# Gated cross-attention block followed by an int8-quantised gated feed-forward

A Trainium2 kernel in raw Bass, and a series of changes to it. Each change is traced through the code, then its result is given.

The kernel normalises `x`, projects queries, keys and values, and splits queries and keys into three bf16 parts that go through DRAM into `QS` and `KS`. For each query block and group of four heads, the tensor engine first runs `max_chunk` products for the row maxima, then `qk` and `pv`, with `act` taking exponentials from a three-bank score ring. After the gated residual it normalises again, rounds activations to integers, transposes them and runs the gate, up and down projections with weights that are rounded to integers as well. Each engine has its own instruction stream in one block, and the buffers are fixed SBUF tensors plus the eight-bank `PS`. Only explicit semaphore counts order the engines and the DMAs against each other.

## The inputs

The reference program's inputs, by name, type and shape:

~~~text
x: float32 [1, 2048, 256]
ctx_768: float32 [1, 1601, 192]
g_xattn: float32 [1]
g_ffn: float32 [1]
L0_xattn_Wq: float32 [256, 256]
L0_xattn_bq: float32 [256]
L0_xattn_Wk: float32 [256, 192]
L0_xattn_bk: float32 [256]
L0_xattn_Wv: float32 [256, 192]
L0_xattn_bv: float32 [256]
L0_xattn_Wo: float32 [256, 256]
L0_xattn_bo: float32 [256]
L0_ffn_clip_x: float32 [1]
L0_ffn_clip_down: float32 [1]
L0_ffn_w_gate: float32 [704, 256]
L0_ffn_w_up: float32 [704, 256]
L0_ffn_w_down: float32 [256, 704]
~~~

## The kernel

This version passes the check below. Parts that the changes do not touch are left out, as marked.

~~~python
from contextlib import ExitStack
import numpy as np
import concourse.bass as bass
from concourse import mybir
F32 = mybir.dt.float32
BF16 = mybir.dt.bfloat16
ALU = mybir.AluOpType
ACT = mybir.ActivationFunctionType
AX = mybir.AxisListType
I32 = mybir.dt.int32
RMAX = bass.bass_isa.ReduceOp.max
P = 128
NQ, D = 2048, 256
NK, DC = 1601, 192
HEADS, HD = 16, 16
SCALE = 1.0 / float(np.sqrt(HD))
FF = 704
EPS = 1e-5
QMAX = 127.0
MAGIC = 1.5 * 2.0 ** 23
TOK = NQ // P
QB = 512
NB = NQ // QB
GH = 4
NG = HEADS // GH
KT = -(-NK // P)
KLAST = NK - (KT - 1) * P
TERMS = 6
SHIFT = TERMS * HD
QROWS = SHIFT + 3
K_PART = [2, 1, 0, 1, 0, 0]
Q_RUNS = [3, 2, 1]
PSLOTS = 4
ROOT_GUESS = 1597463007.0
WARM, WARM_LOAD, WARM_X, WARM_H = 14, 54, 44, 48
LAG = 2
PRING = 4
HALVES = D // P
CC = DC // 2
KCH = [(0, 401), (401, 400), (801, 400), (1201, 400)]
IT = -(-FF // P)
ILAST = FF - (IT - 1) * P
QT = QB // P
TILES = GH * QT
MAIN = NK // 512
TAIL0 = MAIN * 512
CHUNKS = [([i], r) for i in range(TILES) for r in range(MAIN)]
CHUNKS += [(list(range(a, b)), MAIN) for a, b in ((0, 6), (6, 11), (11, TILES))]
NCH = len(CHUNKS)
EARLY = 24
SOON = 7
MXR, SCR = 4, 3
def chunk_plan():
    plan = []
    for s in range(KT):
        who, s, n, total, first = (1, s, SOON, NCH - EARLY, EARLY) if s < SOON else (2, s - SOON, KT - SOON, EARLY, 0)
        plan.append([(who, first + c) for c in range(total * s // n, total * (s + 1) // n)])
    return plan
PLAN = chunk_plan()
def extra_plan():
    plan = {}
    for t in range(12):
        plan.setdefault((2, SOON + t) if t < KT - SOON else (3, t - KT + SOON), []).append(("o", t))
    for k in range(8 + 6):
        plan.setdefault((3, 4 + 8 * k // 14), []).append(("w", k))
    plan[3, 11].append(("d", 0))
    plan[3, KT - 1] = [("p", q) for q in range(4)]
    return plan
EXTRA = extra_plan()
EXTRAS = [e for at in sorted(EXTRA) for e in EXTRA[at]]
LASTP = EXTRAS.index(("p", 0))
def score_bank(g, i):
    return (i + g) % SCR
def score_back(g, i):
    return {0: 1, 1: 4, 2: 4}.get(i, SCR) if g == 0 else SCR
def rows(kt):
    return P if kt < KT - 1 else KLAST
def irows(i):
    return P if i < IT - 1 else ILAST
def build(nc, x, ctxT, WqT, WkT, WvT, WoP, bq, bk, bv, bo, wg, wu, wd, g_x, g_f, clip_x, clip_d, out):
    with ExitStack() as ctx:
        sb = lambda name, shape, dt=F32: ctx.enter_context(nc.sbuf_tensor(name, shape, dt))
        sem = lambda name: ctx.enter_context(nc.semaphore(name))
        x_sb = sb("x_sb", [P, TOK, D])
        KSf = sb("KSf", [P, HEADS * NK // 2])
        KS = KSf[:, :].bitcast(BF16).rearrange("p (h n) -> p h n", h=HEADS)
        QS = sb("QS", [P, NG, GH, QB], BF16)
        V = sb("V", [P, KT, HEADS, 2 * HD])
        probs = sb("probs", [P, PRING, GH, QB])
        big = sb("big", [P, 4 * NQ])
        OT = big[:, 0:2 * NQ].rearrange("p (a n) -> p a n", a=2)
# ... lines 92 to 105 left out
        U = sb("U", [P, 2, QB])
        UT = sb("UT", [P, QB])
        rs = sb("rs", [P, QB // 32])
        R = sb("R", [P, QB])
        stats = sb("stats", [P, TOK, 6])
        mv = sb("mv", [P, TOK, 2])
        std = sb("std", [P, TOK])
        root = sb("root", [P, 3, TOK])
        far = sb("far", [P, 3, TOK])
        rstd = sb("rstd", [P, TOK])
        eps_sb = sb("eps_sb", [P, 1])
        magic = sb("magic", [P, 1])
        unmagic = sb("unmagic", [P, 1])
        scal = sb("scal", [P, 24])
        w_f = xn[:, 0:IT, :]
        wint = xn[:].rearrange("p t d -> p (t d)")[:, IT * D:IT * D + 3 * IT * D // 2].bitcast(BF16).rearrange(
            "p (w i d) -> p w i d", w=3, i=IT)
        wsc = sb("wsc", [P, 3, IT])
        winv = sb("winv", [P, 3, IT])
        PS = ctx.enter_context(nc.psum_tensor("PS", [P, 8, 512], F32))
# ... lines 126 to 152 left out
        q_scr = nc.dram_tensor("q_scr", [HEADS, 3, HD, NQ], BF16, kind="Internal").ap()
        k_scr = nc.dram_tensor("k_scr", [3, HEADS, HD, NK], BF16, kind="Internal").ap()
        m_scr = nc.dram_tensor("m_scr", [3, GH * QB], BF16, kind="Internal").ap()
        x_in = [sem(f"x_in{i}") for i in range(4)]
        ctx_in, wk_in, wq_in, bq_in, wv_in = (sem("ctx_in"), sem("wk_in"), sem("wq_in"), sem("bq_in"), sem("wv_in"))
        wo_in, small_in = (sem("wo_in"), sem("small_in"))
        consts = sem("consts")
        stat_ch, st2, far_ch, u_ch, nm_ch = (sem("stat_ch"), sem("st2"), sem("far_ch"), sem("u_ch"), sem("nm_ch"))
        var_ready, std_ready, rstd_ready, xn_ready = (sem("var_ready"), sem("std_ready"), sem("rstd_ready"), sem("xn_ready"))
        mm_done, evac = (sem("mm_done"), sem("evac"))
        parts_out = [sem(f"parts_out{i}") for i in range(PSLOTS)]
        res_done, mid_cast, parts_done = (sem("res_done"), sem("mid_cast"), sem("parts_done"))
        k_in = [sem(f"k_in{i}") for i in range(NG)]
        q_in = [sem(f"q_in{i}") for i in range(NG)]
        ones_in = sem("ones_in")
        mx_scores, mx_reduced, nparts_ready, m_out, shift_in = (sem("mx_scores"), sem("mx_reduced"), sem("nparts_ready"), sem("m_out"), sem("shift_in"))
        scores, exp_done, probs_free = (sem("scores"), sem("exp_done"), sem("probs_free"))
        u_ready, r_ready, u_free, odd_moved, odd_free = (sem("u_ready"), sem("r_ready"), sem("u_free"), sem("odd_moved"), sem("odd_free"))
        tanh_ready, sig_ready, bias_ch, bias_done = (sem("tanh_ready"), sem("sig_ready"), sem("bias_ch"), sem("bias_done"))
        wload, wmax, wq_ch, wint_ready, diag_ready = (sem("wload"), sem("wmax"), sem("wq_ch"), sem("wint_ready"), sem("diag_ready"))
        extra_mm, extra_done = (sem("extra_mm"), sem("extra_done"))
        o_mm, x2_ready, var2, std2, xn2_ready = (sem("o_mm"), sem("x2_ready"), sem("var2"), sem("std2"), sem("xn2_ready"))
        scales_ready = sem("scales_ready")
        amax_ready, amax_all, sc_ready, f_u, f_xq = (sem("amax_ready"), sem("amax_all"), sem("sc_ready"), sem("f_u"), sem("f_xq"))
        tr_mm, turned_act, turned_dve = (sem("tr_mm"), sem("turned_act"), sem("turned_dve"))
        gu_mm, silu_ready, up_ready, h_pool, h_ready = (sem("gu_mm"), sem("silu_ready"), sem("up_ready"), sem("h_pool"), sem("h_ready"))
        table_in = sem("table_in")
        hmax_ready, hmax_all, sch_ready, hu_ready, hp_ready = (sem("hmax_ready"), sem("hmax_all"), sem("sch_ready"), sem("hu_ready"), sem("hp_ready"))
        hl_ready, hq_ready = (sem("hl_ready"), sem("hq_ready"))
        d_mm, y_tmp, y_ready, y_last, stored = (sem("d_mm"), sem("y_tmp"), sem("y_ready"), sem("y_last"), sem("stored"))
        START = [("k", 0, 0), ("t", 0, 0), ("t", 1, 0), ("k", 0, 1), ("q", 0, 0), ("k", 0, 2), ("k", 0, 3)]
        FIRST = len(START)
        LATER = [("q", 1, 0)] + [("k", 1, c) for c in range(4)]
        for n in range(1, NB):
            LATER += [("t", 0, n), ("t", 1, n), ("q", 0, n), ("q", 1, n)]
        VALUES = [("v", kt, 0) for kt in range(KT)]
        START += LATER + VALUES
        SB = 4
        HOST = 5
        at = {e: i for i, e in enumerate(START)}
        PARTED = [e for e in START if e[0] in "kq"]
# ... lines 194 to 196 left out
        LENT, LOWERED = 3, 2
        OWN = 2
        POOLED = [k for k in range(NB * IT - 2) if k % 3 != 2]
        pooled = lambda k: sum(i <= k for i in POOLED)
        direct = lambda k: k + 1 - pooled(k)
        def tile_read(eng, k):
            if k in POOLED:
                eng.wait_ge(up_ready, pooled(k))
            else:
                eng.wait_ge(h_ready, direct(k))
        def tile_formed(eng, k):
            if k in POOLED:
                eng.wait_ge(h_pool, pooled(k))
            else:
                eng.wait_ge(h_ready, direct(k))
# ... lines 212 to 214 left out
        def _(sp):
            for n in range(4):
                if n == 1:
                    sp.dma_start(ctxa[:, :], ctxT[0:CC, :]).then_inc(ctx_in, 16)
                    sp.dma_start(ctxb[0:CC, :], ctxT[CC:DC, :]).then_inc(ctx_in, 16)
                    sp.dma_start(wq_sb[:, :, :], WqT.rearrange("(a p) m -> p a m", p=P)).then_inc(wq_in, 16)
                sp.dma_start(x_sb[:, 4 * n:4 * n + 4, :], x[512 * n:512 * n + 512, :].rearrange("(t p) d -> p t d", p=P)).then_inc(x_in[n], 16)
            sp.dma_start(wva[:, :], WvT[0:CC, :]).then_inc(wv_in, 16)
            sp.dma_start(wvb[0:CC, :], WvT[CC:DC, :]).then_inc(wv_in, 16)
            sp.dma_start(wvb[CC:CC + 1, :], bv).then_inc(wv_in, 16)
            sp.dma_start(wo_sb[:, :, :], WoP).then_inc(wo_in, 16)
            for k, src in enumerate((g_x, g_f, clip_x, clip_d)):
                sp.dma_start(col(k), src.to_broadcast([P, 1])).then_inc(small_in, 16)
            sp.dma_start(bo_sb[:, :], bo.to_broadcast([P, D])).then_inc(small_in, 16)
            sp.wait_ge(consts, 5)
            sp.dma_start(KS[SHIFT:QROWS, 1:HEADS, :], KS[SHIFT:QROWS, 0:1, :].to_broadcast([3, HEADS - 1, NK])).then_inc(ones_in, 16)
            def parts_to_dram(i, ps=range(3)):
                kind, m, c = PARTED[i]
                w = width(PARTED[i])
                if kind == "k":
                    if 2 in ps:
                        sp.wait_ge(parts_done, i + 1)
                        dst = k_scr.rearrange("s h d n -> (h d) s n")[P * m:P * m + P, :, KCH[c][0]:KCH[c][0] + w]
                        sp.dma_start(dst, parts[:, i % PSLOTS, :, 0:w]).then_inc(parts_out[i % PSLOTS], 16)
                    return
                for p in ps:
                    sp.wait_ge((evac, mid_cast, parts_done)[p], (at[PARTED[i]] if p == 0 else i) + 1)
                    sp.dma_start(q_scr[8 * m:8 * m + 8, p, :, QB * c:QB * c + w], parts[:, i % PSLOTS, p, 0:w]).then_inc(parts_out[i % PSLOTS], 16)
            def all_in_dram(n, first=0):
                for r in range(PSLOTS):
                    last = max([i for i in range(first, n) if i % PSLOTS == r], default=None)
                    if last is not None:
                        sp.wait_ge(parts_out[r], stored_by(r, last + 1))
            def load_k(g):
                for t in range(TERMS):
                    sp.dma_start(KS[HD * t:HD * t + HD, GH * g:GH * g + GH, :],
                                 k_scr[K_PART[t], GH * g:GH * g + GH].rearrange("h d n -> d h n")).then_inc(k_in[g], 16)
            def load_q(b, g):
                r0 = 0
                for n in Q_RUNS:
                    sp.dma_start(QS[r0:r0 + HD * n, g, :, :],
                                 q_scr[GH * g:GH * g + GH, 0:n, :, bass.ds(b * QB, QB)].rearrange("h s d n -> (s d) h n")).then_inc(q_in[g], 16)
                    r0 += HD * n
            def shift(b, g):
                n = group(b, g)
                sp.wait_ge(nparts_ready, n + 1)
                for a in range(4):
                    sp.dma_start(m_scr.rearrange("s (c a r) -> a c s r", c=16, a=4)[a], nparts[32 * a:32 * a + 16, :, :]).then_inc(m_out, 16)
                sp.wait_ge(m_out, 64 * n + 64)
                sp.dma_start(QS[SHIFT:SHIFT + 3, g, :, :], m_scr.rearrange("s (h n) -> s h n", h=GH)).then_inc(shift_in, 16)
                sp.wait_ge(shift_in, 16 * n + 16)
            q0 = part_at[("q", 0, 0)]
            for i in range(HOST):
                parts_to_dram(i)
            all_in_dram(q0 + 1, q0)
            load_q(0, 0)
            all_in_dram(HOST)
            load_k(0)
            load_q(0, 1)
            load_k(1)
            for i in range(HOST, len(PARTED)):
                parts_to_dram(i)
            shift(0, 0)
            all_in_dram(len(PARTED))
# ... lines 279 to 281 left out
            def body(b, last):
                for g in range(NG):
# ... lines 284 to 288 left out
                    if g % 2 and not (last and g == NG - 1):
                        sp.wait_ge(u_free, group(b, g) + 3)
                        for j in range(GH):
                            sp.dma_start(OT[32 * j + HD:32 * j + 2 * HD, g // 2, bass.ds(b * QB, QB)],
                                         OdT[32 * j:32 * j + HD, g // 2, :]).then_inc(odd_moved, 16)
                        sp.wait_ge(odd_moved, 64 * (2 * b + g // 2) + 64)
                        sp.sem_inc(odd_free, 1)
# ... lines 296 to 298 left out
            for t in range(TOK):
                if t < TOK - 4:
                    sp.wait_ge(y_ready, t + 1)
                else:
                    sp.wait_ge(y_last, t - TOK + 5)
                sp.dma_start(out[P * t:P * t + P, :], xn[:, t, :]).then_inc(stored, 16)
            sp.wait_ge(stored, 16 * TOK)
        @block.gpsimd
        def _(pool):
            def const(n, ins):
                ins.then_inc(consts, 1)
                pool.wait_ge(consts, n)
# ... lines 311 to 321 left out
            def low_part(i):
                w = width(PARTED[i])
                s = i % PSLOTS
                pool.wait_ge(mid_cast, i + 1)
                pool.tensor_tensor(parts[:, s, 2, 0:w], pres[:, s, 0:w], parts[:, s, 1, 0:w], ALU.subtract).then_inc(parts_done, 1)
# ... lines 327 to 334 left out
            def w_views(w):
                if w < 2:
                    return w_f, wint[:, w, :, :], IT
                flat = lambda v: v.rearrange("p a b -> p (a b)")[:, 0:2 * FF].rearrange("p (a b) -> p a b", a=2)
                return flat(w_f), flat(wint[:, w]), 2
            def load_weight(w):
                if w < 2:
                    src = (wg, wu)[w]
                    pool.dma_start(w_f[:, 0:IT - 1, :], src[0:(IT - 1) * P, :].rearrange("(i p) d -> p i d", p=P)).then_inc(wload, 16)
                    pool.dma_start(w_f[0:ILAST, IT - 1, :], src[(IT - 1) * P:FF, :]).then_inc(wload, 16)
                else:
                    pool.dma_start(w_views(w)[0], wd.rearrange("(i p) d -> p i d", p=P)).then_inc(wload, 16)
            def round_weight(w):
                wv, wi, nt = w_views(w)
                done = w * (IT + 1)
                pool.wait_ge(wmax, w + 1)
                for i in range(nt):
                    pool.tensor_scalar(wv[:, i, :], wv[:, i, :], winv[:, w, i:i + 1], MAGIC, ALU.mult, ALU.add).then_inc(wq_ch, 1)
                pool.wait_ge(wq_ch, done + nt)
                pool.tensor_scalar(wv, wv, MAGIC + QMAX, MAGIC - QMAX - 1, ALU.min, ALU.max).then_inc(wq_ch, 1)
                pool.wait_ge(wq_ch, done + nt + 1)
                pool.tensor_scalar(wi, wv, -MAGIC, 1.0, ALU.add, ALU.mult).then_inc(wint_ready, 1)
                pool.wait_ge(wint_ready, w + 1)
            pool.wait_ge(evac, at[("t", 1, NB - 1)] + 1)
            pool.wait_ge(parts_done, len(PARTED))
            const(11, pool.memset(w_f[ILAST:P, IT - 1, :], 1.0))
            load_weight(0)
            pool.wait_ge(tanh_ready, 2)
            pool.wait_ge(xn_ready, TOK)
            pool.tensor_scalar(bo_sb[:, :], bo_sb[:, :], col(TGX), 0.0, ALU.mult, ALU.add).then_inc(bias_ch, 1)
            pool.wait_ge(bias_ch, 1)
            for t in range(TOK):
                pool.tensor_tensor(x_sb[:, t, :], x_sb[:, t, :], bo_sb[:, :], ALU.add).then_inc(bias_done, 1)
            pool.wait_ge(parts_done, len(PARTED))
            round_weight(0)
            load_weight(1)
            def outputs(b, last):
                for g in range(NG):
# ... lines 373 to 379 left out
                    else:
                        dst = OT[:, g // 2, bass.ds(b * QB, QB)]
                    pool.tensor_tensor(dst, U[:, g % 2, :], R[:, :], ALU.mult).then_inc(u_free, 1)
                    if last and g == 1:
                        round_weight(1)
# ... lines 385 to 390 left out
            pool.wait_ge(amax_ready, 1)
            pool.partition_all_reduce(col(AALL), col(AMAX), P, RMAX).then_inc(amax_all, 1)
            for k in POOLED:
                n, i = k // IT, k % IT
                r = irows(i)
                pool.wait_ge(up_ready, pooled(k))
                pool.tensor_tensor(hid[0:r, i, QB * n:QB * n + QB], silu[0:r, k % 4, :], upb[0:r, k % 4, :], ALU.mult).then_inc(h_pool, 1)
                if r < P:
                    pool.wait_ge(h_pool, pooled(k))
            pool.wait_ge(hmax_ready, 1)
            pool.partition_all_reduce(col(HALL), col(HMAX), P, RMAX).then_inc(hmax_all, 1)
            pool.wait_ge(sch_ready, 1)
            for n in range(1, NB):
                h = hid[:, LENT:IT - 1, QB * n:QB * n + QB]
                pool.tensor_scalar(h, h, col(INVH), MAGIC, ALU.mult, ALU.add).then_inc(hp_ready, 1)
            for t in range(TOK - 4):
                pool.wait_ge(y_tmp, t + 1)
                pool.tensor_tensor(xn[:, t, :], xn[:, t, :], x_sb[:, t, :], ALU.add).then_inc(y_ready, 1)
        @block.scalar
        def _(act):
# ... lines 411 to 414 left out
            def sqrt_var(n):
                act.wait_ge(var_ready, 4 * n + 4)
                act.activation(std[:, 4 * n:4 * n + 4], mv[:, 4 * n:4 * n + 4, 1], ACT.Sqrt, bias=eps_sb[:, 0:1]).then_inc(std_ready, 1)
            def middle(k):
                w = width(PARTED[k])
                s = k % PSLOTS
                act.wait_ge(res_done, k + 1)
                act.activation(parts[:, s, 1, 0:w], pres[:, s, 0:w], ACT.Identity).then_inc(mid_cast, 1)
            act.wait_ge(consts, 3)
            for i, e in enumerate(START):
                kind, m, c = e
                src = PS[:, i % SB, :]
                if i == 0:
                    sqrt_var(0)
                if i == FIRST:
                    for n in range(1, 4):
                        sqrt_var(n)
                    act.wait_ge(small_in, 80)
                    act.activation(col(TGX), col(TGX), ACT.Tanh).then_inc(tanh_ready, 1)
                    act.activation(col(TGF), col(TGF), ACT.Tanh).then_inc(tanh_ready, 1)
                    act.activation(scal[:, EX:EX + 2], scal[:, CX:CX + 2], ACT.Exp, scale=-1.0).then_inc(sig_ready, 1)
                act.wait_ge(mm_done, i + 1)
                if kind == "t":
                    act.activation(xnT[:, m, QB * c:QB * c + QB], src, ACT.Identity).then_inc(evac, 1)
                elif kind == "v":
                    r = rows(m)
                    act.activation(V[0:r, m, :, 0:HD], src[0:r, 0:D].rearrange("p (h d) -> p h d", h=HEADS), ACT.Identity).then_inc(evac, 1)
                else:
                    w = width(e)
# ... lines 444 to 450 left out
                    act.activation(parts[:, s, 0, 0:w], src[:, 0:w], ACT.Identity, bias=bias)
                    act.activation(pf[:, s, 0:w], src[:, 0:w], ACT.Identity, bias=bias).then_inc(evac, 1)
                    if k > HOST:
                        middle(k - 1)
                    if k == len(PARTED) - 1:
                        middle(k)
            def output_out(b, g):
                n = group(b, g)
                act.wait_ge(probs_free, KT * n + KT + PRING)
                act.wait_ge(u_free, n + 1)
                act.activation(U[:, g % 2, :], PS[:, SCR, :], ACT.Identity).then_inc(u_ready, 1)
            def exps(b, g, kt, between=None):
                n = group(b, g)
                r = rows(kt)
                q = KT * n + kt
                act.wait_ge(probs_free, q + 1)
                for j in range(GH):
                    if j == 2 and between:
                        output_out(*between)
                    act.wait_ge(scores, 4 * q + j + 1)
                    act.activation(probs[0:r, (KT * g + kt) % PRING, j, :], PS[0:r, score_bank(g, GH * kt + j), :], ACT.Exp, scale=SCALE).then_inc(exp_done, 1)
            for r in range(PSLOTS):
                act.wait_ge(parts_out[r], stored_by(r, len(PARTED)))
            for kt in range(LAG):
                exps(0, 0, kt)
            def body(b, last):
                for g in range(NG):
                    for kt in range(LAG, KT):
                        exps(b, g, kt)
                    if not (last and g == NG - 1):
                        for kt in range(LAG):
                            exps(b + (g + 1) // NG, (g + 1) % NG, kt, (b, g) if kt == LAG - 1 else None)
                    else:
                        output_out(b, g)
# ... lines 485 to 487 left out
            act.wait_ge(var2, TOK)
            act.activation(std[:, TOK - 4:TOK], mv[:, TOK - 4:TOK, 1], ACT.Sqrt, bias=eps_sb[:, 0:1]).then_inc(std2, 1)
            act.activation(col(DUMMY), eps_sb[:, 0:1], ACT.Silu).then_inc(table_in, 1)
            act.wait_ge(sc_ready, 1)
            act.wait_ge(xn2_ready, 1)
            def turned_x(n):
                act.wait_ge(tr_mm, n + 1)
                act.activation(xqT[:, :, QB * n:QB * n + QB], PS[:, 4 + n, :].bitcast(BF16).rearrange("p (a q) -> p a q", a=HALVES),
                               ACT.Identity).then_inc(turned_act, 1)
            for n in (1, 3):
                if n == 3:
                    act.wait_ge(xn2_ready, 2)
                act.activation(xn2(n), xn2(n), ACT.Identity, scale=col(INVX), bias=magic[:, 0:1]).then_inc(f_u, 1)
            for n in range(2):
                turned_x(n)
            act.wait_ge(scales_ready, 1)
            for k in range(NB * IT):
                i = k % IT
                r = irows(i)
                act.wait_ge(gu_mm, k + 1)
                if k >= 4:
                    tile_formed(act, k - 4)
                act.activation(silu[0:r, k % 4, :], PS[0:r, 2 * (k % 4), :], ACT.Silu, scale=winv[0:r, 0, i:i + 1]).then_inc(silu_ready, 1)
                if k in POOLED:
                    act.activation(upb[0:r, k % 4, :], PS[0:r, 2 * (k % 4) + 1, :], ACT.Identity, scale=winv[0:r, 1, i:i + 1]).then_inc(up_ready, 1)
            act.wait_ge(sch_ready, 1)
            def round_h(n, r, i0, i1):
                h = hid[0:r, i0:i1, QB * n:QB * n + QB]
                act.activation(h, h, ACT.Identity, scale=scal[0:r, INVH:INVH + 1], bias=magic[0:r, 0:1]).then_inc(hu_ready, 1)
            def lower_clip_h(n, r, i0, i1):
                act.activation(hq[0:r, i0:i1, QB * n:QB * n + QB], hid[0:r, i0:i1, QB * n:QB * n + QB], ACT.Relu,
                               bias=unmagic[0:r, 0:1]).then_inc(hl_ready, 1)
            for n in range(NB):
                i0, i1 = (OWN, IT - 1) if n == 0 else (0, LENT)
# ... lines 522 to 528 left out
        def _(pe):
            def start_tile(i):
# ... lines 531 to 537 left out
                        pe.wait_ge(wk_in, 32)
                    c0, w = KCH[c]
                    pe.matmul(dst[:, 0:w], wka[:, P * m:P * m + P], ctxa[:, c0:c0 + w], start=True, stop=False)
                    mm = pe.matmul(dst[:, 0:w], wkb[:, P * m:P * m + P], ctxb[0:CC, c0:c0 + w], start=False, stop=True)
                elif kind == "t":
                    if m == 0:
                        pe.wait_ge(xn_ready, 4 * c + 4)
                    if m == 0 and c == 0:
                        pe.wait_ge(consts, 2)
                    for t in range(4):
                        mm = pe.transpose(dst[:, P * t:P * t + P], xn[:, 4 * c + t, P * m:P * m + P], ident[:, :])
                elif kind == "q":
                    if m == 0 and c == 0:
# ... lines 551 to 562 left out
            def keep_warm(n, bank):
                for _ in range(n):
                    pe.matmul(PS[:, bank, 0:P], ident[:, :], ident[:, :], start=True, stop=True)
# ... lines 566 to 570 left out
            def max_chunk(b, g, c):
                n = group(b, g)
                tiles, r = CHUNKS[c]
                if c == 0:
                    pe.wait_ge(k_in[g], 96)
                    pe.wait_ge(q_in[g], 48 * b + 48)
                pe.wait_ge(mx_reduced, NCH * n + c + 1)
                bank = 4 + (NCH * g + c) % MXR
                w = 512 if r < MAIN else NK - TAIL0
                for k, i in enumerate(tiles):
                    j, t = i // QT, i % QT
                    mm = pe.matmul(PS[:, bank, k * w:k * w + w], QS[0:SHIFT, g, j, P * t:P * t + P], KS[0:SHIFT, GH * g + j, 512 * r:512 * r + w],
                                   start=True, stop=True)
                mm.then_inc(mx_scores, 1)
            def qk(b, g, kt, j):
                n = group(b, g)
                if kt == 0 and j == 0:
                    pe.wait_ge(shift_in, 16 * n + 16)
                r = rows(kt)
                i = GH * kt + j
                if not (isinstance(n, int) and n == 0 and i < SCR):
                    pe.wait_ge(exp_done, 4 * KT * n + i + 1 - score_back(g, i))
                pe.matmul(PS[0:r, score_bank(g, i), :], KS[0:QROWS, GH * g + j, P * kt:P * kt + r], QS[0:QROWS, g, j, :],
                          start=True, stop=True).then_inc(scores, 1)
            def pv(b, g, kt):
                n = group(b, g)
                r = rows(kt)
                if kt == 0:
                    pe.wait_ge(u_ready, n + 1)
                pe.wait_ge(exp_done, 4 * (KT * n + kt) + 4)
                for j in range(GH):
                    mm = pe.matmul(PS[32 * j:32 * j + 32, SCR, :], V[0:r, kt, GH * g + j, :], probs[0:r, (KT * g + kt) % PRING, j, :],
                                   start=(kt == 0), stop=(kt == KT - 1), skip_group_check=True)
                mm.then_inc(probs_free, 1)
            def step(b, g, kt, pvs, chunks):
                chunks = list(chunks)
                for j in range(GH):
                    if kt is not None:
                        qk(b, g, kt, j)
                    if chunks:
                        max_chunk(*chunks.pop(0))
                    if j == 1 and pvs is not None:
                        pv(*pvs)
                while chunks:
                    max_chunk(*chunks.pop(0))
# ... lines 616 to 621 left out
            pe.wait_ge(evac, len(START))
            pe.wait_ge(ones_in, 16)
            for kt in range(LAG):
                step(0, 0, kt, None, [])
# ... lines 626 to 691 left out
            def turn_x(n):
                pe.wait_ge(f_xq, n + 1)
                dst = PS[:, 4 + n, :].bitcast(BF16)
                for a in range(HALVES):
                    for t in range(4):
                        mm = pe.transpose(dst[:, QB * a + P * t:QB * a + P * t + P], xq[:, 4 * n + t, P * a:P * a + P], identb[:, :])
                mm.then_inc(tr_mm, 1)
            keep_warm(WARM_X, 0)
            pe.wait_ge(x2_ready, TOK)
            turn_x(0)
            for k in range(NB * IT):
                n, i = k // IT, k % IT
                r = irows(i)
                if k == 1:
                    turn_x(1)
                    turn_x(2)
                if k == 2:
                    turn_x(3)
                if k in (0, 2):
                    pe.wait_ge(turned_act, 1 if k == 0 else 2)
                if k == 2:
                    pe.wait_ge(turned_dve, 2)
                if k >= 4:
                    tile_read(pe, k - 4)
                for w in range(2):
                    for a in range(HALVES):
                        mm = pe.matmul(PS[0:r, 2 * (k % 4) + w, :], wT[:, w, a, P * i:P * i + r], xqT[:, a, QB * n:QB * n + QB], start=(a == 0), stop=(a == 1))
                mm.then_inc(gu_mm, 1)
            tile_read(pe, NB * IT - 4)
            keep_warm(WARM_H, 0)
            for t in range(TOK):
                pe.wait_ge(hq_ready, 3 * (t // 4) + 2)
                if t >= 6:
                    pe.wait_ge(y_tmp, t - 5)
                for i in range(IT):
                    r = irows(i)
                    mm = pe.matmul(PS[:, t % 6, 0:D], hq[0:r, i, P * t:P * t + P], wdT[0:r, i, :], start=(i == 0), stop=(i == IT - 1))
                mm.then_inc(d_mm, 1)
        @block.vector
        def _(dve):
            chained = [0]
            def link(ins):
                chained[0] += 1
                ins.then_inc(stat_ch, 1)
                dve.wait_ge(stat_ch, chained[0])
            def stats_of(n):
                dve.wait_ge(x_in[n], 16)
                for t in range(4 * n, 4 * n + 4):
                    chained[0] += 1
                    dve.bn_stats(stats[:, t, :], x_sb[:, t, :]).then_inc(stat_ch, 1)
                dve.wait_ge(stat_ch, chained[0])
                for t in range(4 * n, 4 * n + 4):
                    dve.bn_aggr(mv[:, t, :], stats[:, t, :]).then_inc(var_ready, 1)
            def inverse_root(n):
                dve.wait_ge(std_ready, n + 1)
                dve.reciprocal(rstd[:, 4 * n:4 * n + 4], std[:, 4 * n:4 * n + 4]).then_inc(rstd_ready, 1)
            def normalise(n):
                inverse_root(n)
                dve.wait_ge(rstd_ready, n + 1)
                for t in range(4 * n, 4 * n + 4):
                    dve.tensor_scalar(xn[:, t, :], x_sb[:, t, :], mv[:, t, 0:1], rstd[:, t:t + 1], ALU.subtract, ALU.mult).then_inc(xn_ready, 1)
            def cut(i, step):
                if not 0 <= i < HOST:
                    return
                w = width(PARTED[i])
                s = i % PSLOTS
                if step == 0:
                    dve.wait_ge(evac, at[PARTED[i]] + 1)
                    if i >= PSLOTS:
                        dve.wait_ge(parts_done, i - PSLOTS + 1)
                    dve.tensor_tensor(pres[:, s, 0:w], pf[:, s, 0:w], parts[:, s, 0, 0:w], ALU.subtract).then_inc(res_done, 1)
                elif step == 1:
                    dve.wait_ge(res_done, i + 1)
                    dve.tensor_copy(parts[:, s, 1, 0:w], pres[:, s, 0:w]).then_inc(mid_cast, 1)
                else:
                    dve.wait_ge(mid_cast, i + 1)
                    dve.tensor_tensor(parts[:, s, 2, 0:w], pres[:, s, 0:w], parts[:, s, 1, 0:w], ALU.subtract).then_inc(parts_done, 1)
            stats_of(0)
            normalise(0)
            for i in range(HOST + 1):
                cut(i, 0)
                cut(i - 1, 2)
                cut(i, 1)
            for n in range(1, 4):
                stats_of(n)
            for n in range(1, 4):
                normalise(n)
            dve.sem_inc(probs_free, PRING)
            dve.sem_inc(u_free, 2)
            dve.sem_inc(u_ready, 1)
            dve.sem_inc(odd_free, 2)
            dve.sem_inc(mx_reduced, MXR)
            dve.wait_ge(consts, 7)
            def weight_scales(w):
                nt = IT if w < 2 else 2
                wv = w_f[:, :, :] if w < 2 else w_f.rearrange("p a b -> p (a b)")[:, 0:2 * FF].rearrange("p (a b) -> p a b", a=2)
                dve.wait_ge(wload, (32, 64, 80)[w])
                link(dve.tensor_reduce(wsc[:, w, 0:nt], wv, AX.X, ALU.max, apply_absolute_value=True))
                link(dve.tensor_scalar(wsc[:, w, 0:nt], wsc[:, w, 0:nt], 1.0 / QMAX, None, ALU.mult))
                dve.reciprocal(winv[:, w, 0:nt], wsc[:, w, 0:nt]).then_inc(wmax, 1)
            def reduce_chunk(b, g, c):
                n = group(b, g)
# ... lines 794 to 799 left out
                if c == NCH - 1:
                    dve.wait_ge(mx_reduced, NCH * n + NCH + MXR)
                    dve.tensor_reduce(nm[:, 0:TILES], mx[:, g % 2, :, :], AX.X, ALU.max, negate=True).then_inc(nm_ch, 1)
                    dve.wait_ge(nm_ch, 5 * n + 1)
                    dve.transpose(nmT[:, :], nm[:, :]).then_inc(nm_ch, 1)
# ... lines 805 to 819 left out
            def output_scales():
                dve.wait_ge(scores, 4 * KT * (NB * NG - 1))
                link(dve.tensor_scalar(wsc[:, 2, 0:2], wsc[:, 2, 0:2], col(TGF), None, ALU.mult))
                link(dve.memset(ones, 1.0))
                for a in range(2):
                    last = dve.tensor_scalar(diag[:, a, :], ident[:, :], wsc[:, 2, a:a + 1], None, ALU.mult)
                last.then_inc(diag_ready, 1)
# ... lines 827 to 837 left out
            def second_normalise(n, signal):
                for t in range(4):
                    q = 4 * n + t
                    last = dve.tensor_scalar(xn2(n)[:, t, :], x_sb[:, q, :], mv[:, q, 0:1], rstd[:, q:q + 1], ALU.subtract, ALU.mult)
                if signal:
                    last.then_inc(xn2_ready, 1)
            def x_after(t, src):
                dve.scalar_tensor_tensor(x_sb[:, t, :], src, col(TGX), x_sb[:, t, :], ALU.mult, ALU.add).then_inc(x2_ready, 1)
            def x_stats(t):
                dve.wait_ge(x2_ready, t + 1)
                dve.bn_stats(stats[:, t, :], x_sb[:, t, :]).then_inc(st2, 1)
            def x_ends(t0, t1):
                dve.tensor_reduce(far[:, 0, t0:t1], x_sb[:, t0:t1, :], AX.X, ALU.max).then_inc(far_ch, 1)
                dve.tensor_reduce(far[:, 1, t0:t1], x_sb[:, t0:t1, :], AX.X, ALU.min).then_inc(far_ch, 1)
# ... lines 852 to 881 left out
            def body(b, last):
                done = 0
                for g in range(NG):
# ... lines 885 to 906 left out
                    dve.wait_ge(u_ch, 2 * n + 1)
                    dve.reciprocal(rs[:, :], UT[:, HD:QB:32]).then_inc(u_ch, 1)
                    dve.wait_ge(u_ch, 2 * n + 2)
                    dve.wait_ge(u_free, n + 2)
# ... lines 911 to 915 left out
            dve.wait_ge(odd_free, 2 * NB)
            dve.tensor_tensor(OdT[:, 1, :], U[:, 1, :], R[:, :], ALU.mult).then_inc(u_free, 1)
            dve.wait_ge(sig_ready, 1)
            link(dve.tensor_scalar(scal[:, EX:EX + 2], scal[:, EX:EX + 2], 1.0, None, ALU.add))
# ... lines 920 to 926 left out
            for t in range(TOK - 4, TOK):
                dve.wait_ge(st2, t + 1)
                dve.bn_aggr(mv[:, t, :], stats[:, t, :]).then_inc(var2, 1)
            x_ends(TOK - 4, TOK)
            dve.wait_ge(var2, TOK)
# ... lines 932 to 937 left out
            link(dve.tensor_tensor(far[:, 2, :], far[:, 2, :], rstd[:, :], ALU.mult))
            dve.tensor_reduce(col(AMAX), far[:, 2, :], AX.X, ALU.max).then_inc(amax_ready, 1)
            second_normalise(3, True)
            dve.wait_ge(amax_all, 1)
            link(dve.tensor_scalar(col(SX), col(AALL), col(SIGX), 1.0 / QMAX, ALU.mult, ALU.mult))
            link(dve.reciprocal(col(INVX), col(SX)))
            dve.sem_inc(sc_ready, 1)
            def round_x(n):
                chained[0] += 1
                dve.tensor_scalar(xn2(n), xn2(n), col(INVX), MAGIC, ALU.mult, ALU.add).then_inc(stat_ch, 1)
            def clip_x(n):
                if n % 2:
                    dve.wait_ge(f_u, n // 2 + 1)
                else:
                    dve.wait_ge(stat_ch, chained[0])
                link(dve.tensor_scalar(xq[:, 4 * n:4 * n + 4, :], xn2(n), -MAGIC, QMAX, ALU.add, ALU.min))
                dve.tensor_scalar(xq[:, 4 * n:4 * n + 4, :], xq[:, 4 * n:4 * n + 4, :], -QMAX - 1, None, ALU.max).then_inc(f_xq, 1)
            round_x(0)
            clip_x(0)
            dve.tensor_scalar(winv[:, 0:2, :], wsc[:, 0:2, :], col(SX), None, ALU.mult).then_inc(scales_ready, 1)
            clip_x(1)
            round_x(2)
            clip_x(2)
            clip_x(3)
            for n in range(2, 4):
                dve.wait_ge(tr_mm, n + 1)
                dve.tensor_copy(xqT[:, :, QB * n:QB * n + QB], PS[:, 4 + n, :].bitcast(BF16).rearrange("p (a q) -> p a q", a=HALVES)).then_inc(turned_dve, 1)
            dve.wait_ge(scales_ready, 1)
            hm = hmx
            link(dve.memset(hm[:, 0:NB * IT], 0.0))
            BACK = 2
            for k in range(NB * IT + BACK):
                if k < NB * IT and k not in POOLED:
                    n, i = k // IT, k % IT
                    r = irows(i)
                    dve.wait_ge(silu_ready, k + 1)
                    dve.scalar_tensor_tensor(hid[0:r, i, QB * n:QB * n + QB], PS[0:r, 2 * (k % 4) + 1, :], winv[0:r, 1, i:i + 1],
                                             silu[0:r, k % 4, :], ALU.mult, ALU.mult).then_inc(h_ready, 1)
                if k >= BACK:
                    q = k - BACK
# ... lines 978 to 981 left out
            link(last)
            dve.tensor_reduce(col(HMAX), hm[:, 0:NB * IT], AX.X, ALU.max).then_inc(hmax_ready, 1)
            dve.wait_ge(hmax_all, 1)
            link(dve.tensor_scalar(col(SH), col(HALL), col(SIGD), 1.0 / QMAX, ALU.mult, ALU.mult))
            link(dve.reciprocal(col(INVH), col(SH)))
            dve.sem_inc(sch_ready, 1)
            def round_h(n, i0, i1):
                chained[0] += 1
                h = hid[:, i0:i1, QB * n:QB * n + QB]
                dve.tensor_scalar(h, h, col(INVH), MAGIC, ALU.mult, ALU.add).then_inc(stat_ch, 1)
                dve.wait_ge(stat_ch, chained[0])
            def clip_h(n):
                q = lambda r, i0, i1: hq[0:r, i0:i1, QB * n:QB * n + QB]
                def both(r, i0, i1):
                    link(dve.tensor_scalar(q(r, i0, i1), hid[0:r, i0:i1, QB * n:QB * n + QB], -MAGIC, QMAX, ALU.add, ALU.min))
                    dve.tensor_scalar(q(r, i0, i1), q(r, i0, i1), -QMAX - 1, None, ALU.max).then_inc(hq_ready, 1)
                if n == 0:
                    dve.wait_ge(hu_ready, 1)
# ... lines 1000 to 1002 left out
                else:
# ... lines 1004 to 1006 left out
                    for k, (r, i0, i1) in enumerate(((P, 0, LOWERED), (ILAST, IT - 1, IT))):
                        dve.wait_ge(hl_ready, 2 * n - 1 + k)
                        dve.tensor_scalar(q(r, i0, i1), q(r, i0, i1), 2 * QMAX + 1, -QMAX - 1, ALU.min, ALU.add).then_inc(hq_ready, 1)
            def scaled(n):
                for t in range(4 * n, 4 * n + 4):
                    dve.wait_ge(d_mm, t + 1)
                    dve.tensor_tensor(xn[:, t, :], PS[:, t % 6, 0:D], wrow, ALU.mult).then_inc(y_tmp, 1)
                    if n == NB - 1:
                        dve.wait_ge(y_tmp, t + 1)
                        dve.tensor_tensor(xn[:, t, :], xn[:, t, :], x_sb[:, t, :], ALU.add).then_inc(y_last, 1)
# ... lines 1017 to 1024 left out
def _wo_rows(wo):
    import numpy as _np
    pairs = wo.reshape(2, 2, 4, 16, 256).transpose(2, 1, 3, 0, 4)
    laid = _np.zeros((4, 2, 16, 4, 256), wo.dtype)
    laid[:, :, :, 0:2] = pairs
    laid[:, 0, :, 2] = pairs[:, 0, :, 1]
    laid[:, 0, :, 3] = pairs[:, 1, :, 1]
    return laid.reshape(128, 4, 256)
def kernel(**inputs):
# ... lines 1034 to 1050 left out
    aps = [nc.dram_tensor("in_" + k, v.shape, _mybir.dt.from_np(v.dtype), kind="ExternalInput").ap() for k, v in laid.items()]
    out = nc.dram_tensor("out", (2048, 256), _mybir.dt.float32, kind="ExternalOutput").ap()
# ... lines 1053 to 1056 left out
~~~

## The check

Each version is built for the chip and then run in the instruction-level simulator with its race detector on. The run must end, and the outputs must be finite and agree with the reference within bounds. A version can fail by a data race (a PSUM bank conflict among them), a semaphore race, a deadlock, NaN or inf, wrong values, a read of memory that it has not written, or a refusal by the build. The simulator fills memory that was never written with NaN and refuses most reads of bytes that still belong to an earlier tile.

## Change 1, to the kernel above

~~~diff
--- before.py
+++ after.py
@@ -32,7 +32,7 @@
 Q_RUNS = [3, 2, 1]
 PSLOTS = 4
 ROOT_GUESS = 1597463007.0
-WARM, WARM_LOAD, WARM_X, WARM_H = 14, 54, 44, 48
+WARM, WARM_LOAD, WARM_X, WARM_H = 14, 54, 50, 48
 LAG = 2
 PRING = 4
 HALVES = D // P
@@ -172,7 +172,6 @@
         wload, wmax, wq_ch, wint_ready, diag_ready = (sem("wload"), sem("wmax"), sem("wq_ch"), sem("wint_ready"), sem("diag_ready"))
         extra_mm, extra_done = (sem("extra_mm"), sem("extra_done"))
         o_mm, x2_ready, var2, std2, xn2_ready = (sem("o_mm"), sem("x2_ready"), sem("var2"), sem("std2"), sem("xn2_ready"))
-        scales_ready = sem("scales_ready")
         amax_ready, amax_all, sc_ready, f_u, f_xq = (sem("amax_ready"), sem("amax_all"), sem("sc_ready"), sem("f_u"), sem("f_xq"))
         tr_mm, turned_act, turned_dve = (sem("tr_mm"), sem("turned_act"), sem("turned_dve"))
         gu_mm, silu_ready, up_ready, h_pool, h_ready = (sem("gu_mm"), sem("silu_ready"), sem("up_ready"), sem("h_pool"), sem("h_ready"))
@@ -494,13 +493,10 @@
                 act.wait_ge(tr_mm, n + 1)
                 act.activation(xqT[:, :, QB * n:QB * n + QB], PS[:, 4 + n, :].bitcast(BF16).rearrange("p (a q) -> p a q", a=HALVES),
                                ACT.Identity).then_inc(turned_act, 1)
-            for n in (1, 3):
-                if n == 3:
-                    act.wait_ge(xn2_ready, 2)
+            for n in (0, 2):
                 act.activation(xn2(n), xn2(n), ACT.Identity, scale=col(INVX), bias=magic[:, 0:1]).then_inc(f_u, 1)
-            for n in range(2):
+            for n in range(3):
                 turned_x(n)
-            act.wait_ge(scales_ready, 1)
             for k in range(NB * IT):
                 i = k % IT
                 r = irows(i)
@@ -704,13 +700,13 @@
                 r = irows(i)
                 if k == 1:
                     turn_x(1)
+                if k == 2:
                     turn_x(2)
-                if k == 2:
                     turn_x(3)
                 if k in (0, 2):
-                    pe.wait_ge(turned_act, 1 if k == 0 else 2)
+                    pe.wait_ge(turned_act, 1 if k == 0 else 3)
                 if k == 2:
-                    pe.wait_ge(turned_dve, 2)
+                    pe.wait_ge(turned_dve, 1)
                 if k >= 4:
                     tile_read(pe, k - 4)
                 for w in range(2):
@@ -941,28 +937,26 @@
             dve.wait_ge(amax_all, 1)
             link(dve.tensor_scalar(col(SX), col(AALL), col(SIGX), 1.0 / QMAX, ALU.mult, ALU.mult))
             link(dve.reciprocal(col(INVX), col(SX)))
+            link(dve.tensor_scalar(winv[:, 0:2, :], wsc[:, 0:2, :], col(SX), None, ALU.mult))
             dve.sem_inc(sc_ready, 1)
             def round_x(n):
                 chained[0] += 1
                 dve.tensor_scalar(xn2(n), xn2(n), col(INVX), MAGIC, ALU.mult, ALU.add).then_inc(stat_ch, 1)
             def clip_x(n):
                 if n % 2:
+                    dve.wait_ge(stat_ch, chained[0])
+                else:
                     dve.wait_ge(f_u, n // 2 + 1)
-                else:
-                    dve.wait_ge(stat_ch, chained[0])
                 link(dve.tensor_scalar(xq[:, 4 * n:4 * n + 4, :], xn2(n), -MAGIC, QMAX, ALU.add, ALU.min))
                 dve.tensor_scalar(xq[:, 4 * n:4 * n + 4, :], xq[:, 4 * n:4 * n + 4, :], -QMAX - 1, None, ALU.max).then_inc(f_xq, 1)
-            round_x(0)
+            round_x(1)
             clip_x(0)
-            dve.tensor_scalar(winv[:, 0:2, :], wsc[:, 0:2, :], col(SX), None, ALU.mult).then_inc(scales_ready, 1)
             clip_x(1)
-            round_x(2)
+            round_x(3)
             clip_x(2)
             clip_x(3)
-            for n in range(2, 4):
-                dve.wait_ge(tr_mm, n + 1)
-                dve.tensor_copy(xqT[:, :, QB * n:QB * n + QB], PS[:, 4 + n, :].bitcast(BF16).rearrange("p (a q) -> p a q", a=HALVES)).then_inc(turned_dve, 1)
-            dve.wait_ge(scales_ready, 1)
+            dve.wait_ge(tr_mm, NB)
+            dve.tensor_copy(xqT[:, :, QB * (NB - 1):NQ], PS[:, 7, :].bitcast(BF16).rearrange("p (a q) -> p a q", a=HALVES)).then_inc(turned_dve, 1)
             hm = hmx
             link(dve.memset(hm[:, 0:NB * IT], 0.0))
             BACK = 2
~~~

The change has `act` round blocks 0 and 2 and turn blocks 0 to 2, leaves the vector engine the rest, and moves the `winv` scaling before `sc_ready`, dropping `scales_ready`. Two things are to be checked: whether `act` rounds `xn2(0)` and `xn2(2)` only after `second_normalise` has written them, and whether banks 4 to 7 are all copied into `xqT` before the `k == 2` matmuls overwrite any.

After `second_normalise(3, True)` the vector engine runs `dve.wait_ge(amax_all, 1)` and three `link(...)` calls, on `SX`, `INVX` and `winv`, each awaiting its own `stat_ch` count; then comes `dve.sem_inc(sc_ready, 1)`. The removed `round_x(0)` and `round_x(2)` read blocks 0 and 2 in this same stretch, so those were normalised ahead of it. The Trainium skill (PSUM — Partial Sum Buffer) calls the VectorE queue strict FIFO, so the awaited links cover these writes. `act.wait_ge(sc_ready, 1)` thus orders both roundings and the scaled `winv`.

`turn_x(n)` fills bank `4 + n`. `turned_x` runs for 0, 1 and 2, emptying banks 4 to 6 and raising `turned_act` to 3. The vector engine empties `PS[:, 7, :]` once `tr_mm` is 4, raising `turned_dve` to 1. Matmuls of `k` 0 and 1 use banks 0 to 3. Before `k == 2` writes banks 4 and 5, the tensor engine awaits counts 3 and 1, and all four `turn_x` calls precede those waits, so they can be met.

Verdict: it passes the check.

Result: the version passed the check.

## Change 2, on top of change 1

~~~diff
--- before.py
+++ after.py
@@ -716,7 +716,7 @@
             tile_read(pe, NB * IT - 4)
             keep_warm(WARM_H, 0)
             for t in range(TOK):
-                pe.wait_ge(hq_ready, 3 * (t // 4) + 2)
+                pe.wait_ge(hq_ready, 2 * (t // 4) + 2)
                 if t >= 6:
                     pe.wait_ge(y_tmp, t - 5)
                 for i in range(IT):
~~~

The change lowers the `hq_ready` count that the tensor engine awaits before each down-projection tile from `3 * (t // 4) + 2` to `2 * (t // 4) + 2`. Two things are to be checked: whether the increments `clip_h` makes for blocks above 0 match a step of two, and whether every `i` slice of `hq` that a tile's matmuls read is written once that count is reached.

The replaced line, `3 * (t // 4) + 2`, counts two increments for block 0 and three for each later block. In `clip_h` the `else` branch ends with a loop over `(P, 0, LOWERED)` and `(ILAST, IT - 1, IT)`, which makes the last two of those three, first for slices 0 and 1, then for slice 5. The totals after blocks 0 to 3 are therefore 2, 5, 8 and 11, while the new waits are 2, 4, 6 and 8. A step of two does not match.

`t = 4` opens block 1 and now waits for 4. That is the loop's first trip. The second trip, which waits for `hl_ready` 2 and writes `hq` rows 0 to 63 of slice 5, columns 512 to 1023, makes the fifth. The matmul with `i = 5` and `r = 64` reads columns 512 to 639 of that slice, and the `y_tmp` wait begins only at `t >= 6`. Blocks 2 and 3 fall short by two and three, but this tile comes first. Its read is unordered against the vector engine's write.

Verdict: it fails with a data race.

Result: the version failed with a data race.

~~~text
RaceCondition: Single-core race (core 0)
READ(big) without proper synchronization with prior op WRITE(big) which is DVE instruction #1227, but this READ is only synchronized with DVE instructions through #1226.
Prior Instruction I-8797 : DVE TensorScalarPtr wait:S[hl_ready]>=2 out=[dt.bfloat16@big_set+10752:[[16384, 64], [1, 512]]] in=[dt.bfloat16@big_set+10752:[[16384, 64], [1, 512]], 255, -128] op0=AluOpType.min reverse0=False op1=AluOpType.add reverse1=False apply_transpose=False is_tensor_scalar_addr=False is_scalar_tensor_tensor=False is_tensor_tensor_scan=False negate_second_output=False  update:S[hq_ready]++1
[cut]
~~~

## Change 3, to the kernel above

~~~diff
--- before.py
+++ after.py
@@ -44,9 +44,10 @@
 TILES = GH * QT
 MAIN = NK // 512
 TAIL0 = MAIN * 512
-CHUNKS = [([i], r) for i in range(TILES) for r in range(MAIN)]
+CHUNKS = [([i], r) for r in range(MAIN) for i in range(TILES)]
 CHUNKS += [(list(range(a, b)), MAIN) for a, b in ((0, 6), (6, 11), (11, TILES))]
 NCH = len(CHUNKS)
+KSPLIT = 1024
 EARLY = 24
 SOON = 7
 MXR, SCR = 4, 3
@@ -113,6 +114,7 @@
         root = sb("root", [P, 3, TOK])
         far = sb("far", [P, 3, TOK])
         rstd = sb("rstd", [P, TOK])
+        shift1 = sb("shift1", [P, TOK])
         eps_sb = sb("eps_sb", [P, 1])
         magic = sb("magic", [P, 1])
         unmagic = sb("unmagic", [P, 1])
@@ -158,6 +160,7 @@
         wo_in, small_in = (sem("wo_in"), sem("small_in"))
         consts = sem("consts")
         stat_ch, st2, far_ch, u_ch, nm_ch = (sem("stat_ch"), sem("st2"), sem("far_ch"), sem("u_ch"), sem("nm_ch"))
+        shift_ready, xn_act = (sem("shift_ready"), sem("xn_act"))
         var_ready, std_ready, rstd_ready, xn_ready = (sem("var_ready"), sem("std_ready"), sem("rstd_ready"), sem("xn_ready"))
         mm_done, evac = (sem("mm_done"), sem("evac"))
         parts_out = [sem(f"parts_out{i}") for i in range(PSLOTS)]
@@ -245,10 +248,10 @@
                     last = max([i for i in range(first, n) if i % PSLOTS == r], default=None)
                     if last is not None:
                         sp.wait_ge(parts_out[r], stored_by(r, last + 1))
-            def load_k(g):
+            def load_k(g, n0=0, n1=NK):
                 for t in range(TERMS):
-                    sp.dma_start(KS[HD * t:HD * t + HD, GH * g:GH * g + GH, :],
-                                 k_scr[K_PART[t], GH * g:GH * g + GH].rearrange("h d n -> d h n")).then_inc(k_in[g], 16)
+                    sp.dma_start(KS[HD * t:HD * t + HD, GH * g:GH * g + GH, n0:n1],
+                                 k_scr[K_PART[t], GH * g:GH * g + GH, :, n0:n1].rearrange("h d n -> d h n")).then_inc(k_in[g], 16)
             def load_q(b, g):
                 r0 = 0
                 for n in Q_RUNS:
@@ -268,8 +271,10 @@
                 parts_to_dram(i)
             all_in_dram(q0 + 1, q0)
             load_q(0, 0)
+            all_in_dram(HOST - 1)
+            load_k(0, 0, KSPLIT)
             all_in_dram(HOST)
-            load_k(0)
+            load_k(0, KSPLIT, NK)
             load_q(0, 1)
             load_k(1)
             for i in range(HOST, len(PARTED)):
@@ -360,7 +365,8 @@
             const(11, pool.memset(w_f[ILAST:P, IT - 1, :], 1.0))
             load_weight(0)
             pool.wait_ge(tanh_ready, 2)
-            pool.wait_ge(xn_ready, TOK)
+            pool.wait_ge(xn_ready, 8)
+            pool.wait_ge(xn_act, 8)
             pool.tensor_scalar(bo_sb[:, :], bo_sb[:, :], col(TGX), 0.0, ALU.mult, ALU.add).then_inc(bias_ch, 1)
             pool.wait_ge(bias_ch, 1)
             for t in range(TOK):
@@ -429,6 +435,10 @@
                 if i == FIRST:
                     for n in range(1, 4):
                         sqrt_var(n)
+                    for n in (2, 3):
+                        act.wait_ge(shift_ready, n - 1)
+                        for t in range(4 * n, 4 * n + 4):
+                            act.activation(xn[:, t, :], x_sb[:, t, :], ACT.Identity, scale=rstd[:, t:t + 1], bias=shift1[:, t:t + 1]).then_inc(xn_act, 1)
                     act.wait_ge(small_in, 80)
                     act.activation(col(TGX), col(TGX), ACT.Tanh).then_inc(tanh_ready, 1)
                     act.activation(col(TGF), col(TGF), ACT.Tanh).then_inc(tanh_ready, 1)
@@ -541,7 +551,10 @@
                     mm = pe.matmul(dst[:, 0:w], wkb[:, P * m:P * m + P], ctxb[0:CC, c0:c0 + w], start=False, stop=True)
                 elif kind == "t":
                     if m == 0:
-                        pe.wait_ge(xn_ready, 4 * c + 4)
+                        if c < 2:
+                            pe.wait_ge(xn_ready, 4 * c + 4)
+                        else:
+                            pe.wait_ge(xn_act, 4 * c - 4)
                     if m == 0 and c == 0:
                         pe.wait_ge(consts, 2)
                     for t in range(4):
@@ -574,6 +587,8 @@
                 if c == 0:
                     pe.wait_ge(k_in[g], 96)
                     pe.wait_ge(q_in[g], 48 * b + 48)
+                if g == 0 and c == TILES * KSPLIT // 512:
+                    pe.wait_ge(k_in[0], 192)
                 pe.wait_ge(mx_reduced, NCH * n + c + 1)
                 bank = 4 + (NCH * g + c) % MXR
                 w = 512 if r < MAIN else NK - TAIL0
@@ -742,12 +757,13 @@
                 dve.wait_ge(stat_ch, chained[0])
                 for t in range(4 * n, 4 * n + 4):
                     dve.bn_aggr(mv[:, t, :], stats[:, t, :]).then_inc(var_ready, 1)
+            RORD = {0: 1, 2: 2, 3: 3, 1: 4}
             def inverse_root(n):
                 dve.wait_ge(std_ready, n + 1)
                 dve.reciprocal(rstd[:, 4 * n:4 * n + 4], std[:, 4 * n:4 * n + 4]).then_inc(rstd_ready, 1)
             def normalise(n):
                 inverse_root(n)
-                dve.wait_ge(rstd_ready, n + 1)
+                dve.wait_ge(rstd_ready, RORD[n])
                 for t in range(4 * n, 4 * n + 4):
                     dve.tensor_scalar(xn[:, t, :], x_sb[:, t, :], mv[:, t, 0:1], rstd[:, t:t + 1], ALU.subtract, ALU.mult).then_inc(xn_ready, 1)
             def cut(i, step):
@@ -772,10 +788,16 @@
                 cut(i, 0)
                 cut(i - 1, 2)
                 cut(i, 1)
-            for n in range(1, 4):
-                stats_of(n)
-            for n in range(1, 4):
-                normalise(n)
+                if i == 0:
+                    stats_of(1)
+            stats_of(2)
+            stats_of(3)
+            for n in (2, 3):
+                inverse_root(n)
+                dve.wait_ge(rstd_ready, RORD[n])
+                dve.scalar_tensor_tensor(shift1[:, 4 * n:4 * n + 4], mv[:, 4 * n:4 * n + 4, 0], -1.0, rstd[:, 4 * n:4 * n + 4],
+                                         ALU.mult, ALU.mult).then_inc(shift_ready, 1)
+            normalise(1)
             dve.sem_inc(probs_free, PRING)
             dve.sem_inc(u_free, 2)
             dve.sem_inc(u_ready, 1)
~~~

The change splits group 0's `KS` load at `KSPLIT`, orders `CHUNKS` by key range, and has `act` normalise blocks 2 and 3 through `shift1`. Two things are to be checked: whether `k_in[0]` at 96 means that all six DMAs of the first part have landed, and whether `shift_ready` and `xn_act` order `shift1`, `rstd` and `xn` between their writers and readers.

`load_k` issues `TERMS` = 6 DMAs of 16 increments each, so the first call brings `k_in[0]` to 96 and the second, on the same semaphore, to 192. Between the calls `sp` runs `all_in_dram(HOST)`, whose waits are on `parts_out`, so all twelve DMAs can be in flight together. The Trainium skill (DMA: Bandwidth & Descriptors) says that each engine that a DMA uses posts its own increment and that a later DMA's early completions can fill an earlier one's count. With 15 from the sixth DMA and 1 from the seventh, `k_in[0]` is 96. `pe.wait_ge(k_in[g], 96)` then passes, and `max_chunk` reads `KS[0:SHIFT, ...]` while part of rows 80 to 95 is still missing.

`inverse_root(2)` and `inverse_root(3)` raise `rstd_ready` to 2 and 3, as `RORD` awaits, before `shift1` is written. `act` awaits `shift_ready` 1 and 2 before reading `rstd` and `shift1`. `xn_act` gains 4 per block, and the transposes await 4 and 8. That place holds; the wait for 96 is a semaphore race.

Verdict: it fails with a semaphore race.

Result: the version failed with a semaphore race.

~~~text
SemaphoreRace: PE (I-2716) waits for semaphore $132 k_in0 >= 96, which can be met by SP (I-92) (incremented it to 16), SP (I-93) (incremented it to 32), SP (I-94) (incremented it to 48), SP (I-95) (incremented it to 64), SP (I-96) (incremented it to 80), SP (I-97) (incremented it to 96) and also by SP (I-97) (incremented it to 96), SP (I-102) (incremented it to 112), SP (I-103) (incremented it to 128), SP (I-104) (incremented it to 144), SP (I-105) (incremented it to 160), SP (I-106) (incremented it to 176): on hardware the wait may pass after either.
~~~

## Change 4, to the kernel above

~~~diff
--- before.py
+++ after.py
@@ -32,7 +32,7 @@
 Q_RUNS = [3, 2, 1]
 PSLOTS = 4
 ROOT_GUESS = 1597463007.0
-WARM, WARM_LOAD, WARM_X, WARM_H = 14, 54, 44, 48
+WARM, WARM_LOAD, WARM_X, WARM_H = 14, 46, 44, 48
 LAG = 2
 PRING = 4
 HALVES = D // P
@@ -44,9 +44,10 @@
 TILES = GH * QT
 MAIN = NK // 512
 TAIL0 = MAIN * 512
-CHUNKS = [([i], r) for i in range(TILES) for r in range(MAIN)]
+CHUNKS = [([i], r) for r in range(MAIN) for i in range(TILES)]
 CHUNKS += [(list(range(a, b)), MAIN) for a, b in ((0, 6), (6, 11), (11, TILES))]
 NCH = len(CHUNKS)
+KSPLIT = 1024
 EARLY = 24
 SOON = 7
 MXR, SCR = 4, 3
@@ -113,6 +114,7 @@
         root = sb("root", [P, 3, TOK])
         far = sb("far", [P, 3, TOK])
         rstd = sb("rstd", [P, TOK])
+        shift1 = sb("shift1", [P, TOK])
         eps_sb = sb("eps_sb", [P, 1])
         magic = sb("magic", [P, 1])
         unmagic = sb("unmagic", [P, 1])
@@ -158,6 +160,7 @@
         wo_in, small_in = (sem("wo_in"), sem("small_in"))
         consts = sem("consts")
         stat_ch, st2, far_ch, u_ch, nm_ch = (sem("stat_ch"), sem("st2"), sem("far_ch"), sem("u_ch"), sem("nm_ch"))
+        shift_ready, xn_act = (sem("shift_ready"), sem("xn_act"))
         var_ready, std_ready, rstd_ready, xn_ready = (sem("var_ready"), sem("std_ready"), sem("rstd_ready"), sem("xn_ready"))
         mm_done, evac = (sem("mm_done"), sem("evac"))
         parts_out = [sem(f"parts_out{i}") for i in range(PSLOTS)]
@@ -245,10 +248,10 @@
                     last = max([i for i in range(first, n) if i % PSLOTS == r], default=None)
                     if last is not None:
                         sp.wait_ge(parts_out[r], stored_by(r, last + 1))
-            def load_k(g):
+            def load_k(g, n0=0, n1=NK):
                 for t in range(TERMS):
-                    sp.dma_start(KS[HD * t:HD * t + HD, GH * g:GH * g + GH, :],
-                                 k_scr[K_PART[t], GH * g:GH * g + GH].rearrange("h d n -> d h n")).then_inc(k_in[g], 16)
+                    sp.dma_start(KS[HD * t:HD * t + HD, GH * g:GH * g + GH, n0:n1],
+                                 k_scr[K_PART[t], GH * g:GH * g + GH, :, n0:n1].rearrange("h d n -> d h n")).then_inc(k_in[g], 16)
             def load_q(b, g):
                 r0 = 0
                 for n in Q_RUNS:
@@ -268,8 +271,10 @@
                 parts_to_dram(i)
             all_in_dram(q0 + 1, q0)
             load_q(0, 0)
+            all_in_dram(HOST - 1)
+            load_k(0, 0, KSPLIT)
             all_in_dram(HOST)
-            load_k(0)
+            load_k(0, KSPLIT, NK)
             load_q(0, 1)
             load_k(1)
             for i in range(HOST, len(PARTED)):
@@ -360,7 +365,8 @@
             const(11, pool.memset(w_f[ILAST:P, IT - 1, :], 1.0))
             load_weight(0)
             pool.wait_ge(tanh_ready, 2)
-            pool.wait_ge(xn_ready, TOK)
+            pool.wait_ge(xn_ready, 8)
+            pool.wait_ge(xn_act, 8)
             pool.tensor_scalar(bo_sb[:, :], bo_sb[:, :], col(TGX), 0.0, ALU.mult, ALU.add).then_inc(bias_ch, 1)
             pool.wait_ge(bias_ch, 1)
             for t in range(TOK):
@@ -429,6 +435,10 @@
                 if i == FIRST:
                     for n in range(1, 4):
                         sqrt_var(n)
+                    for n in (2, 3):
+                        act.wait_ge(shift_ready, n - 1)
+                        for t in range(4 * n, 4 * n + 4):
+                            act.activation(xn[:, t, :], x_sb[:, t, :], ACT.Identity, scale=rstd[:, t:t + 1], bias=shift1[:, t:t + 1]).then_inc(xn_act, 1)
                     act.wait_ge(small_in, 80)
                     act.activation(col(TGX), col(TGX), ACT.Tanh).then_inc(tanh_ready, 1)
                     act.activation(col(TGF), col(TGF), ACT.Tanh).then_inc(tanh_ready, 1)
@@ -541,7 +551,10 @@
                     mm = pe.matmul(dst[:, 0:w], wkb[:, P * m:P * m + P], ctxb[0:CC, c0:c0 + w], start=False, stop=True)
                 elif kind == "t":
                     if m == 0:
-                        pe.wait_ge(xn_ready, 4 * c + 4)
+                        if c < 2:
+                            pe.wait_ge(xn_ready, 4 * c + 4)
+                        else:
+                            pe.wait_ge(xn_act, 4 * c - 4)
                     if m == 0 and c == 0:
                         pe.wait_ge(consts, 2)
                     for t in range(4):
@@ -574,6 +587,8 @@
                 if c == 0:
                     pe.wait_ge(k_in[g], 96)
                     pe.wait_ge(q_in[g], 48 * b + 48)
+                if g == 0 and c == TILES * KSPLIT // 512:
+                    pe.wait_ge(k_in[0], 192)
                 pe.wait_ge(mx_reduced, NCH * n + c + 1)
                 bank = 4 + (NCH * g + c) % MXR
                 w = 512 if r < MAIN else NK - TAIL0
@@ -742,12 +757,13 @@
                 dve.wait_ge(stat_ch, chained[0])
                 for t in range(4 * n, 4 * n + 4):
                     dve.bn_aggr(mv[:, t, :], stats[:, t, :]).then_inc(var_ready, 1)
+            RORD = {0: 1, 2: 2, 3: 3, 1: 4}
             def inverse_root(n):
                 dve.wait_ge(std_ready, n + 1)
                 dve.reciprocal(rstd[:, 4 * n:4 * n + 4], std[:, 4 * n:4 * n + 4]).then_inc(rstd_ready, 1)
             def normalise(n):
                 inverse_root(n)
-                dve.wait_ge(rstd_ready, n + 1)
+                dve.wait_ge(rstd_ready, RORD[n])
                 for t in range(4 * n, 4 * n + 4):
                     dve.tensor_scalar(xn[:, t, :], x_sb[:, t, :], mv[:, t, 0:1], rstd[:, t:t + 1], ALU.subtract, ALU.mult).then_inc(xn_ready, 1)
             def cut(i, step):
@@ -772,10 +788,16 @@
                 cut(i, 0)
                 cut(i - 1, 2)
                 cut(i, 1)
-            for n in range(1, 4):
-                stats_of(n)
-            for n in range(1, 4):
-                normalise(n)
+                if i == 0:
+                    stats_of(1)
+            stats_of(2)
+            stats_of(3)
+            for n in (2, 3):
+                inverse_root(n)
+                dve.wait_ge(rstd_ready, RORD[n])
+                dve.scalar_tensor_tensor(shift1[:, 4 * n:4 * n + 4], mv[:, 4 * n:4 * n + 4, 0], -1.0, rstd[:, 4 * n:4 * n + 4],
+                                         ALU.mult, ALU.mult).then_inc(shift_ready, 1)
+            normalise(1)
             dve.sem_inc(probs_free, PRING)
             dve.sem_inc(u_free, 2)
             dve.sem_inc(u_ready, 1)
~~~

The change shortens `WARM_LOAD`, splits the first `load_k(0)` in two with `CHUNKS` reordered, and moves half of the first normalisation to `act`. Two things are to be checked: whether the pool's bias addition into `x_sb` follows every normalising read of it, and whether the counts 96 and 192 on `k_in[0]` each stand for the `KS` columns that `max_chunk` then reads.

The normalising reads of `x_sb` are four `dve.tensor_scalar` per block in `normalise(0)` and `normalise(1)`, eight increments of `xn_ready`, and four `act.activation` per block for blocks 2 and 3, eight increments of `xn_act`. The pool waits for `xn_ready` 8 and `xn_act` 8 before its `x_sb` additions, so all sixteen reads are finished. This place holds.

`max_chunk` waits for `k_in[0]` 96 at `c == 0` and 192 at `c == 32`, the first chunk with `r = 2`. Twelve DMAs of 16 make 192, so that count is the full total. The 96 is not tied to the first six: `load_k(0, KSPLIT, NK)` increments the same semaphore, and `all_in_dram(HOST)` before it waits on `parts_out`. By the Trainium skill (DMA: Bandwidth & Descriptors), completion is not FIFO per issuing engine, and an intermediate value does not say which bytes have landed. Ten increments from the sixth DMA and six from the seventh also reach 96, and chunk 0 then reads columns 0 to 511 of rows still being filled. The wait is a semaphore race.

Verdict: it fails with a semaphore race.

Result: the version failed with a semaphore race.

~~~text
SemaphoreRace: PE (I-2708) waits for semaphore $132 k_in0 >= 96, which can be met by SP (I-92) (incremented it to 16), SP (I-93) (incremented it to 32), SP (I-94) (incremented it to 48), SP (I-95) (incremented it to 64), SP (I-96) (incremented it to 80), SP (I-97) (incremented it to 96) and also by SP (I-97) (incremented it to 96), SP (I-102) (incremented it to 112), SP (I-103) (incremented it to 128), SP (I-104) (incremented it to 144), SP (I-105) (incremented it to 160), SP (I-106) (incremented it to 176): on hardware the wait may pass after either.
~~~
